# A change to a kernel

A Trainium2 kernel in raw Bass. Each change is traced through the code before it is run; then its result is given, and at the end why.

## The inputs

From the reference program:

~~~python
kernel_name = 'mk_gnn_ffn_d1_gnn_r8_190ec1'
~~~

The reference program's inputs, by name, type and shape:

~~~text
x: float32 [12500, 256]
src: int32 [212500]
dst: int32 [212500]
edge_weight: float32 [212500]
L0_gnn_W1: float32 [256, 256]
L0_gnn_W2: float32 [256, 256]
L0_gnn_gamma: float32 [256]
L0_gnn_beta: float32 [256]
L0_ffn_router_w: float32 [8, 256]
L0_ffn_w1: float32 [8, 256, 256]
L0_ffn_b1: float32 [8, 256]
L0_ffn_w2: float32 [8, 256, 256]
L0_ffn_b2: float32 [8, 256]
~~~

## The kernel

This version passes the check below. Parts that the changes do not touch are left out, as marked.

~~~python
import concourse.bass as bass
from concourse import mybir
from contextlib import ExitStack
F32 = mybir.dt.float32
FR = mybir.dt.float32r
BF16 = mybir.dt.bfloat16
I32 = mybir.dt.int32
U32 = mybir.dt.uint32
ALU = mybir.AluOpType
ACT = mybir.ActivationFunctionType
AX = mybir.AxisListType
N = 12500
F = 256
E = 212500
P = 128
R = 125
NB = N // R
PE_P = 125
EC = 1700
GC = 5
NG = EC // GC
# ... lines 22 to 37 left out
GB = 60
# ... lines 39 to 47 left out
BE = 2 * GE2
EIGHTH = GE2 // 8
PADN = 2048
STRIDE = KC * P
RMAX = PADN + (NB - 1) * STRIDE + KC * P
ZROW = RMAX + PADN + 8
NDUMP = 5
GFILL = 90
FILL0 = 10
MW = 16 * RW
VC = P + 4
WC = 96
XR = 4
SB = 4
SBS = [(b, SB) for b in range(0, NB - 2 * SB, SB)] + [(b, 2) for b in range(NB - 2 * SB, NB, 2)]
NS = len(SBS)
# ... lines 64 to 69 stand in the diff
NBB = 3
NDG = 4
PC = 4
PIECES = [(b, k, PC) for b in range(NB) for k in range(0, KM, PC)]
NU = len(PIECES)
EARLY = [(34, 32), (62, 60), (92, 88)]
HPH = [n for _, n in EARLY] + [NB]
SEQ = [(b, k) for p in range(4) for b in range(2) for k in range(p * PC, (PC, 2 * PC, 3 * PC, KC)[p])]
SEQ += [(b, k) for b in range(2, NB) for k in range(KC)]
FIRST = [2 * PC * p for p in range(4)]
WAT = [36 + 4 * q for q in range(2 * WP)]
MAINS = [o for o, (b, k) in enumerate(SEQ) if k < KM]
LR, HR, SRD = 8, 3, 4
GR, GRL, SR, HR2 = 12, 20, 12, 9
IOW = 6
LEAD = 5
# ... lines 86 to 89 left out
    def done(self, i):
        i.then_inc(self.s, 1)
        self.n += 1
# ... lines 93 to 118 left out
def l2_before(i, ex):
    return NEXP * pairs_before(i) + ex * (SBS[i][1] // 2)
def moe_order(chunks, first, up, down, end):
# ... lines 122 to 124 left out
    for t in range(NS + 2):
        flow[0] = chunks(t) if t < NS else iter(())
        nxt = first(t - 1, tick) if 1 <= t <= NS else iter(())
        if t >= 2:
            i = t - 2
            up(i, 0, tick)
            for ex in range(NEXP):
                if ex + 1 < NEXP:
# ... lines 133 to 142 left out
def build(nc, x, src, dst, ew, W1, W2, gamma, beta, rw, w1, b1, w2, b2, out, force=None):
# ... lines 144 to 147 left out
    msgd = nc.dram_tensor("msgd", (ZROW + 1, RW), F32, kind="Internal").ap()
    sbd = nc.dram_tensor("sbd", (1, G2 * GE2), BF16, kind="Internal").ap()
    loopd = [nc.dram_tensor(f"loopd{k}", (N, 1), F32, kind="Internal").ap() for k in range(2)]
    def msg_piece(b, k, n):
        r0 = PADN + b * STRIDE + k * P
        return msgd[r0:r0 + n * P, :].rearrange("(p k) r -> p (k r)", k=n)
    with ExitStack() as ctx:
        def sb(name, shape, dt=F32):
            return ctx.enter_context(nc.sbuf_tensor(name, shape, dt))
        def sem(name):
            return ctx.enter_context(nc.semaphore(name))
        ident = sb("ident", [P, P])
        iota_f = sb("iota_f", [P, P])
        iota_p = sb("iota_p", [P, 1])
        W1s = sb("W1s", [P, 2, F])
        W2s = sb("W2s", [P, 2, F])
# ... lines 164 to 170 stand in the diff
        psum = [ctx.enter_context(nc.psum_tensor(f"ps{i}", [P, 512], F32)) for i in range(8)]
        class Cut:
            def __init__(self, t):
                self.t, self.at, self.end = t, 0, t.shape[1]
            def __call__(self, n, p=P):
                a = self.at
                self.at += n
                assert self.at <= self.end, (self.at, self.end)
                return self.t[0:p, a:a + n]
        phase = ExitStack()
        A = Cut(phase.enter_context(nc.sbuf_tensor("A", [P, 34620], F32)))
        def half(n, p=P):
            return A((n + 1) // 2, p).bitcast(BF16)
        SBRF = [half(max(2 * G2 * JC, BE)) for i in range(3)]
        SBR = [t[:, 0:BE] for t in SBRF]
        CUMF = half(BE)
        CUM = [CUMF[0:NB], half(BE, NB)]
        vals = half(G2 * 7 * JC, JP)
        corr = half(G2 * JC, JP)
        VV = [half(VC * JC, JP) for i in range(2)]
        T1 = half(JC * JC, JP)
        tabP = half(2 * P, JP)
        tabT16 = half(JC * 2, JP)
        Em = half(JC * P, WC)
        identb = half(P)
        dlb = [half(WC) for i in range(2)]
        dlT = [half(P, WC) for i in range(2)]
        msg = [A(MW) for i in range(3)]
        A.at = A.at - 3 * MW
# ... lines 200 to 205 stand in the diff
        r0z = A(2 * G2)
        sbb = CUMF[0:G2, 0:GE2]
        inner = ExitStack()
        raw = Cut(inner.enter_context(nc.sbuf_tensor("raw", [P, 4 * GE2], F32)))
        rS, rD, rW, rB = (raw(GE2, G2) for i in range(4))
        inner.close()
        OHP = [phase.enter_context(nc.sbuf_tensor(f"OHP{i}", [JP, P * JC], BF16)) for i in range(2)]
        DT = [phase.enter_context(nc.sbuf_tensor(f"DT{i}", [P, 512], FR)) for i in range(8)]
        winH, winL = ([phase.enter_context(nc.sbuf_tensor(f"win{n}{i}", [P, F], FR)) for i in range(3)] for n in "HL")
        winR = [phase.enter_context(nc.sbuf_tensor(f"winR{i}", [P, F], F32)) for i in range(3)]
        wS = SBRF[0].bitcast(F32)[0:JP, 0:G2 * JC]
        sqS = SBRF[1].bitcast(F32)[0:JP, 0:G2 * JC]
        bS, eqS = (SBRF[2][0:JP, k * G2 * JC:(k + 1) * G2 * JC] for k in range(2))
        cut = Cut(tabT)
        ones = cut(P)
# ... lines 221 to 251 left out
        loopC, loopR = (winR[0][:, k * G2:(k + 1) * G2] for k in range(2))
        loopD = winR[1][0:G2 // 2, :].rearrange("p (h n) -> p h n", h=2)
        loopI = winR[2][0:G2 // 2, 0:2].bitcast(I32)
        idxI = [cut(4).bitcast(I32) for i in range(4)]
        cut.at = 3 * P
# ... lines 257 to 297 left out
        cut = Cut(X0)
# ... lines 299 to 302 left out
        raw = Cut(X0)
        raw.at = cut_d = cut.at
# ... lines 305 to 315 left out
        cst, padz, ld_src, ld_dst, ld_ew, st_sb = (sem(n) for n in ("cst", "padz", "ld_src", "ld_dst", "ld_ew", "st_sb"))
# ... lines 317 to 320 left out
        vio, vsum, flg, ld_W, ld_pre, pre_t, pre_c = (sem(n) for n in ("vio", "vsum", "flg", "ld_W", "ld_pre", "pre_t", "pre_c"))
        own_v, own_f, own_g = sem("own_v"), sem("own_f"), sem("own_g")
# ... lines 323 to 338 left out
        d2_tt, d2_tc, tsp, d2_lg, d2_k, rt_s, rt_e, rt_c = (sem(n) for n in ("d2_tt", "d2_tc", "tsp", "d2_lg", "d2_k", "rt_s", "rt_e", "rt_c"))
        d2_ct, d2_cc, d2_b2, d2_o2 = (sem(n) for n in ("d2_ct", "d2_cc", "d2_b2", "d2_o2"))
        l1s, gel, hhi, hlo, l2s, moe = (sem(n) for n in ("l1s", "gel", "hhi", "hlo", "l2s", "moe"))
        one_way = ExitStack()
        def sem_1(name):
            return one_way.enter_context(nc.semaphore(name))
# ... lines 345 to 357 left out
        def pool_begin(e):
            e.iota(iota_f[:, :].bitcast(I32), pattern=[[1, P]], base=0, channel_multiplier=0).then_inc(cst, 1)
            e.iota(iota_p[:, :].bitcast(I32), pattern=[[0, 1]], base=0, channel_multiplier=1).then_inc(cst, 1)
            e.memset(ident[:, :], 0.0).then_inc(cst, 1)
            e.memset(ones, 1.0).then_inc(cst, 1)
            e.wait_ge(cst, 4)
            e.affine_select(out=ident[:, :], in_=ident[:, :], compare_op=ALU.not_equal, fill=1.0,
                            base=0, pattern=[[-1, P]], channel_multiplier=1).then_inc(cst, 1)
            e.affine_select(out=lowT, in_=ones, compare_op=ALU.is_gt, fill=0.0,
                            base=0, pattern=[[1, P]], channel_multiplier=-1).then_inc(cst, 1)
            e.memset(zrow, 0.0).then_inc(cst, 1)
        def sp_begin(e):
# ... lines 370 to 381 left out
            e.wait_ge(cst, 7)
            for r0 in (0, RMAX):
                e.dma_start(msgd[r0:r0 + PADN, :].rearrange("(p k) r -> p k r", p=P),
                            zrow[:, 0:RW].rearrange("p (o r) -> p o r", o=1).broadcast_to([P, PADN // P, RW])).then_inc(fillm, 16)
            e.dma_start(msgd[RMAX + PADN:ZROW + 1, :], zrow[0:ZROW + 1 - RMAX - PADN, 0:RW]).then_inc(fillm, 16)
            for k in range(2):
                e.dma_start(loopd[k].rearrange("(p n) o -> p (n o)", p=R), zrow[0:R, 0:NB]).then_inc(fillm, 16)
            e.wait_ge(sbr, 1)
            e.dma_start(sbd.rearrange("o (g k) -> g (o k)", k=GE2), sbb).then_inc(st_sb, 16)
            load_x(XR)
            load_x(XR + 1)
            e.wait_ge(st_sb, 16)
            e.wait_ge(knd, 2)
            for k in range(3):
                load_blocks(e, k)
            for i in range(XR + 2, NX):
                load_x(i)
        def rows10(t, i):
            return t.rearrange("(p n) f -> p (n f)", n=NB)[:, i * XB * F:(i + 1) * XB * F]
        def load_blocks(e, k):
            e.dma_start(SBR[k % 3][0:112], sbd[:, k * BE:(k + 1) * BE].broadcast_to([112, BE])).then_inc(ld_sb[k % 3], 16)
# ... lines 403 to 409 stand in the diff
            e.dma_start(pre[20:36, :], rw.rearrange("e (k p) -> (e k) p", p=P)).then_inc(ld_pre, 16)
            for i in range(NX):
                e.wait_ge(ln_v, i + 1)
                e.activation(nrm[:, 0:XB], nrm[:, 0:XB], ACT.Sqrt).then_inc(ln_sq, 1)
                e.wait_ge(ln_ab, i + 1)
                for j in range(XB):
                    a = lnx[i % XR][:, j * F:(j + 1) * F]
                    e.activation(a, a, ACT.Identity, bias=nrm[:, XB + j:XB + j + 1], scale=nrm[:, j:j + 1]).then_inc(ln_h, 1)
                e.wait_ge(ln_h, XB * (i + 1))
                both(e, rows10(h1, i), lnx[i % XR], st_x[i % XR])
        def pe_begin(e):
            e.wait_ge(cst, 6)
            e.wait_ge(edg, 2)
            e.matmul(psum[7][:, 0:G2], ones[0:G2, 0:P], diag, start=True, stop=True).then_inc(r0t, 1)
            for w, raw_ in enumerate((rD, rS, rW, rB)):
                if w == 0:
# ... lines 426 to 428 left out
                for q in range(4):
# ... lines 430 to 432 left out
                    for j in range(4):
                        m = e.transpose(psum[k % 7][0:JP, j * G2:(j + 1) * G2],
                                        raw_[:, (4 * q + j) * JP:(4 * q + j + 1) * JP], ident[0:G2, 0:G2])
# ... lines 436 to 438 left out
            e.transpose(psum[7][:, 0:36], pre[:, :], ident[0:36, 0:36]).then_inc(pre_t, 1)
        def dve_begin(e, own):
# ... lines 441 to 447 left out
            e.wait_ge(cst, 1)
            own.done(e.tensor_copy(iota_f[:, :], iota_f[:, :].bitcast(I32)))
            e.wait_ge(cst, 2)
# ... lines 451 to 469 left out
            e.tensor_copy(sbb, rB).then_inc(sbr, 1)
            own.done(e.tensor_scalar(r0f, rD[:, 0:1], float(N - P), None, ALU.min))
            ready()
            e.wait_ge(cst, 6)
            e.tensor_scalar(diag, ident[0:G2, 0:G2], r0f, None, ALU.mult).then_inc(edg, 1)
            e.tensor_scalar(rD, rD, r0f, -64.0, ALU.subtract, ALU.add).then_inc(edg, 1)
            e.wait_ge(edg, 3)
            own.done(e.tensor_reduce(viol[0:G2, 0:1], rD, AX.X, ALU.max))
            own.done(e.tensor_reduce(viol[0:G2, 1:2], rD, AX.X, ALU.min))
            ready()
            own.done(e.tensor_scalar(viol[0:G2, 0:1], viol[0:G2, 0:1], 63.0, None, ALU.is_gt))
            own.done(e.tensor_scalar(viol[0:G2, 1:2], viol[0:G2, 1:2], -64.0, None, ALU.is_lt))
        def dve_constants(e, own):
            def ready():
                e.wait_ge(own_v, own.n)
# ... lines 485 to 490 stand in the diff
            own.done(e.tensor_scalar(low4, lowT, 4.0, None, ALU.mult))
            own.done(e.tensor_copy(identb, ident[:, :]))
            own.done(e.tensor_scalar(tabP.rearrange("p (q l) -> p q l", l=2),
                                     iota_f[0:JP, :].rearrange("p (q o) -> p q o", o=1).broadcast_to([JP, P, 2]), 4.0, None, ALU.mult))
            own.done(e.tensor_copy(tabT16.rearrange("p (t l) -> p t l", l=2),
                                   i16[0:JP].rearrange("p (t o) -> p t o", o=1).broadcast_to([JP, JC, 2])))
            own.done(e.tensor_scalar(sb1, iota_p[0:NB, :].broadcast_to([NB, 2]), float(STRIDE), None, ALU.mult))
            own.done(e.tensor_scalar(pm, iota_p[:, :], 4.0, None, ALU.mult))
            own.done(e.memset(base[:, 0:1], 0.0))
            own.done(e.memset(r0z, 0.0))
            own.done(e.tensor_scalar(c2p, iota_p[:, :], 16.0, 2.0, ALU.is_lt, ALU.mult))
            own.done(e.tensor_scalar(cm1, iota_p[:, :], 16.0, -1.0, ALU.is_ge, ALU.mult))
            own.done(e.tensor_scalar(nb1, iota_p[:, :], -64.0, None, ALU.add))
            own.done(e.tensor_scalar(t1e, iota_f[0:WC, :], -64.0, None, ALU.add))
            own.done(e.tensor_scalar(mske, i16[0:WC], 0.0, None, ALU.mult))
# ... lines 506 to 518 left out
            for k in range(2):
                S = rhsS[k].rearrange("p (s v) -> p s v", v=WC)
                own.done(e.tensor_tensor(S[:, :, 3], sb1, S[:, :, 2], ALU.subtract))
# ... lines 522 to 526 left out
        def dve_values(e, own):
# ... lines 528 to 559 left out
            own.done(e.tensor_tensor(w3, w3, V4[:, :, :, 4, :], ALU.subtract))
            ready()
            own.done(e.tensor_tensor(V4[:, :, :, 2, :], q3, V4[:, :, :, 1, :], ALU.subtract))
            own.done(e.tensor_copy(V4[:, :, :, 5, :], w3))
            ready()
            e.tensor_tensor(V4[:, :, :, 6, :], w3, V4[:, :, :, 5, :], ALU.subtract).then_inc(knd, 1)
            e.wait_ge(knd, 2)
        def dve_norm(e, own, i):
            a = lnx[i % XR]
            e.wait_ge(ld_x[i % XR], 32 * (i // XR + 1))
            if i:
                e.wait_ge(ln_ab, i)
            for j in range(XB):
                own.done(e.bn_stats(stats[:, 6 * j:6 * j + 6], a[:, j * F:(j + 1) * F]))
            e.wait_ge(own_v, own.n)
            for j in range(XB):
                own.done(e.bn_aggr(mv[:, 2 * j:2 * j + 2], stats[:, 6 * j:6 * j + 6]))
            e.wait_ge(own_v, own.n)
            if i:
                e.wait_ge(ln_h, XB * i)
            e.tensor_scalar(nrm[:, 0:XB], mv3[:, :, 1], EPS, None, ALU.add).then_inc(ln_v, 1)
            e.wait_ge(ln_sq, i + 1)
            own.done(e.reciprocal(nrm[:, 0:XB], nrm[:, 0:XB]))
            e.wait_ge(own_v, own.n)
            e.scalar_tensor_tensor(nrm[:, XB:2 * XB], mv3[:, :, 0], -1.0, nrm[:, 0:XB], ALU.mult, ALU.mult).then_inc(ln_ab, 1)
        def dve_weights(e):
            e.wait_ge(pre_t, 1)
            e.tensor_copy(gbT[:, :], psum[7][:, 0:4]).then_inc(pre_c, 1)
            e.tensor_copy(b1T[:, :, :].rearrange("p e m -> p (e m)"), psum[7][:, 4:20]).then_inc(pre_c, 1)
            e.tensor_copy(rwT[:, :, :], psum[7][:, 20:36].rearrange("p (e k) -> p k e", k=2)).then_inc(pre_c, 1)
            e.wait_ge(pre_c, 3)
        def h1_stored(e):
            for k in range(XR):
                e.wait_ge(st_x[k], 32 * len(range(k, NX, XR)))
        def dve_sums(e, own, k):
            B, C = SBR[k % 3][0:NB], CUM[k % 2]
            e.wait_ge(ld_sb[k % 3], 16 * (k // 3 + 1))
            own.done(e.tensor_scalar(B, B, iota_p[0:NB, :], None, ALU.is_equal))
            if k >= 2:
                e.wait_ge(selr, k - 1)
            B4, C4 = (t.rearrange("p (s q k) -> p s q k", s=2, q=8) for t in (B, C))
            e.wait_ge(own.s, own.n)
            own.done(e.tensor_tensor(C4[:, :, 0:4, :], B4[:, :, 0:8:2, :], B4[:, :, 1:8:2, :], ALU.add))
            e.wait_ge(own.s, own.n)
            own.done(e.tensor_tensor(C4[:, :, 4:6, :], C4[:, :, 0:4:2, :], C4[:, :, 1:4:2, :], ALU.add))
            e.wait_ge(own.s, own.n)
            own.done(e.tensor_tensor(C4[:, :, 6, :], C4[:, :, 4, :], C4[:, :, 5, :], ALU.add))
        def dve_counts(e, own, k):
            C = CUM[k % 2]
            C4 = C.rearrange("p (s q k) -> p s q k", s=2, q=8)
# ... lines 610 to 613 left out
            n = C.rearrange("p (s k) -> p s k", s=2)[:, :, GE2 - 1]
# ... lines 615 to 619 left out
        def dve_cells(e, own, k):
            B, C = SBR[k % 3][0:NB], CUM[k % 2]
# ... lines 622 to 624 left out
            B4, C4 = (t.rearrange("p (s q k) -> p s q k", s=2, q=8) for t in (B, C))
# ... lines 626 to 631 left out
            own.done(e.scalar_tensor_tensor(uT, base[:, g_], float(PADN), cbT[:, g_], ALU.add, ALU.subtract))
            e.wait_ge(own.s, own.n)
            own.done(e.scalar_tensor_tensor(S[:, :, 1], cbT[:, g_], -1.0, S[:, :, 0], ALU.add, ALU.subtract))
            own.done(e.tensor_scalar(S[:, :, 4], uT, 0.0, None, ALU.max))
            e.wait_ge(own.s, own.n)
            e.scalar_tensor_tensor(S[:, :, 5], uT, 0.0, S[:, :, 4], ALU.max, ALU.subtract).then_inc(rhsr, 1)
        def dve_slots(e, own, k):
# ... lines 639 to 646 left out
            own.done(e.tensor_tensor(posI, posI, corr[:, 2 * k * JC:2 * (k + 1) * JC], ALU.subtract))
# ... lines 648 to 654 left out
        def dve_place(e, own, g):
            s_ = slice((g % 2) * JC, (g % 2 + 1) * JC)
            V = VV[g % 2].rearrange("p (h c l) -> p h c l", h=8, l=2)
# ... lines 658 to 727 left out
        def pe_select(e, k, s_):
            B, C = SBR[k % 3], CUM[k % 2]
# ... lines 730 to 733 left out
            for j in range(JC):
# ... lines 735 to 737 left out
                m = e.matmul(psum[0][0:JP, o:o + WC], C[:, at:at + JP], one_, start=False, stop=True)
            if s_ == 1:
                m.then_inc(selr, 1)
        def pe_place(e, g):
            O = OHP[g % 2][:, :].rearrange("p (h q l) -> p h q l", q=P, l=2)
            V = VV[g % 2].rearrange("p (h c l) -> p h c l", h=8, l=2)
# ... lines 744 to 809 left out
        def act_messages(e):
            def nodes(g):
# ... lines 812 to 814 left out
                e.activation(dlb[g % 2][:, 0:48], psum[1][:, 0:48], ACT.Copy).then_inc(dlc, 1)
            def turned(g):
# ... lines 817 to 819 left out
                e.activation(dlT[g % 2], psum[1][0:WC, 2 * P:3 * P], ACT.Copy).then_inc(dtc, 1)
# ... lines 821 to 857 left out
        def pool_messages(e):
            def split(g):
                e.wait_ge(ld_w[g % 3], 16 * (g // 3 + 1))
                if g >= 3:
                    e.wait_ge(exq, 8 * (g - 2))
                e.tensor_copy(winH[g % 3][:, :], winR[g % 3][:, :]).then_inc(wsl, 1)
                e.wait_ge(wsl, 2 * g + 1)
                e.tensor_tensor(winL[g % 3][:, :], winR[g % 3][:, :], winH[g % 3][:, :].bitcast(F32), ALU.subtract).then_inc(wsl, 1)
# ... lines 866 to 868 left out
            split(0)
            split(1)
            for g in range(G2):
                if g + 2 < G2:
                    split(g + 2)
# ... lines 874 to 889 left out
        def sp_messages(e):
# ... lines 891 to 894 left out
            def window(g):
# ... lines 896 to 900 left out
                e.dma_start(winR[g % 3][:, :], h1[bass.ds(v[0], P), :]).then_inc(ld_w[g % 3], 16)
            def fill(b):
                r0 = PADN + b * STRIDE + FROW
                e.dma_start(msgd[r0:r0 + STRIDE - FROW, :].rearrange("(p k) r -> p (k r)", k=4), zrow[0:(STRIDE - FROW) // 4]).then_inc(fillm, 16)
# ... lines 905 to 926 left out
        def dve_tails(e, own):
# ... lines 928 to 944 left out
            own.done(e.tensor_tensor(groups(tailO), first, first[:, :, 0:1].broadcast_to([P, NT, TB]), ALU.subtract))
            own.done(e.tensor_tensor(groups(tailD), groups(tailP[:, 1:NB + 1]), first[:, :, 0:1].broadcast_to([P, NT, TB]), ALU.subtract))
            ready()
            own.done(e.tensor_reduce(tailW, tailD[0:1, :], AX.X, ALU.max))
            own.done(e.tensor_tensor(tailV, tailV, tailO, ALU.subtract))
# ... lines 950 to 953 left out
            own.done(e.scalar_tensor_tensor(tailI, tailO, iota_p[:, :], tailI, ALU.is_le, ALU.subtract))
# ... lines 955 to 965 left out
        def dve_verdict(e, own):
# ... lines 967 to 978 left out
            own.done(e.tensor_tensor(tmpv, base[:, 1:G2 + 1], base[:, 0:G2], ALU.subtract))
# ... lines 980 to 986 left out
            own.done(e.tensor_tensor(tmpv[:, 0:G2 - 2], ceT[:, 0:G2 - 2], cbT[:, 1:G2 - 1], ALU.subtract))
# ... lines 988 to 992 left out
            own.done(e.tensor_tensor(tmpv[0:1, 0:G2 - 2], starts[:, 2:G2], starts[:, 0:G2 - 2], ALU.subtract))
# ... lines 994 to 1024 left out
        def pe_verdict(e):
            e.wait_ge(vio, 1)
            for i, t in enumerate((loopC, loopR)):
                for k in range(2):
                    m = e.transpose(psum[1][0:G2 // 2, (2 * i + k) * P:(2 * i + k + 1) * P], t[:, k * G2 // 2:(k + 1) * G2 // 2], ident[:, :])
# ... lines 1030 to 1035 left out
            e.transpose(psum[0][0:R, 128:128 + NB], loopT[0], ident[0:NB, 0:NB]).then_inc(vsum, 1)
        def pe_dense1_y(e, i, aT):
            b0, n = SBS[i]
            for k in range(2):
# ... lines 1040 to 1043 left out
                for j in range(n):
                    m = e.transpose(psum[q][:, j * R:(j + 1) * R], acc[0:R, (b0 + j) * F + k * P:(b0 + j) * F + (k + 1) * P], ident[0:R, 0:R])
# ... lines 1046 to 1056 left out
        def act_dense1_y(e, i, aT):
# ... lines 1058 to 1060 left out
            for k in range(2):
                e.wait_ge(d1_tr, 2 * i + k + 1)
                e.activation(aT[:, k * 512:k * 512 + n * R], psum[2 + (4 * i + k) % 6][:, 0:n * R], ACT.Copy).then_inc(d1_cp, 1)
            for m_ in range(2):
                e.wait_ge(d1_mm, 2 * i + m_ + 1)
                e.activation(acc[:, b0 * F + m_ * n * R:b0 * F + (m_ + 1) * n * R], psum[2 + (4 * i + 2 + m_) % 6][:, 0:n * R],
                             ACT.Copy).then_inc(d1_y, 1)
# ... lines 1068 to 1099 left out
        def pe_bn(e, aT):
            e.wait_ge(d1_y, 2 * NS)
            for i, (b0, n) in enumerate(SBS):
                e.wait_ge(d1_h, 2 * (i + 1))
                for h in range(0, n, 2):
# ... lines 1105 to 1107 left out
                    for j in range(h, h + 2):
                        for m_ in range(2):
                            at = (j - h) * F + m_ * P
                            m = e.transpose(psum[w % 8][0:R, at:at + P], aT[i % 2][:, m_ * 512 + j * R:m_ * 512 + (j + 1) * R], ident[:, :])
# ... lines 1112 to 1132 left out
        class Read:
            def __init__(self, stack):
                def st(name, n, dt=F32):
                    return stack.enter_context(nc.sbuf_tensor(name, [P, n], dt))
# ... lines 1137 to 1140 left out
                self.low = [st(f"low{i}", PC * RW, FR) for i in range(LR)]
                self.tailL = [st(f"tailL{i}", RW, FR) for i in range(2)]
                self.tailH = [st(f"tailH{i}", F, FR) for i in range(2)]
                self.tailS = [st(f"tailS{i}", R, FR) for i in range(2)]
                self.mH = [st(f"mH{i}", PC * F, FR) for i in range(HR)]
                self.S = [st(f"S{i}", PC * R, FR) for i in range(SRD)]
# ... lines 1147 to 1175 left out
        def act_read(e, B):
            def high(u):
# ... lines 1178 to 1190 left out
                e.activation(H, L3[:, :, 0:F], ACT.Copy).then_inc(r_hi, 1)
            def tail(j):
# ... lines 1193 to 1195 left out
                e.activation(B.tailH[j % 2][:, :], B.tail[j % 2][:, 0:F], ACT.Copy).then_inc(t_hi, 1)
# ... lines 1197 to 1206 left out
        def pool_read(e, B):
# ... lines 1208 to 1215 left out
            for u, (b, k, n) in enumerate(PIECES):
# ... lines 1217 to 1220 left out
                if not whole(u):
                    e.wait_ge(r_hi, split_upto(u, whole))
                    terms_free(e, u, r_mm)
                    e.tensor_tensor(Lo[:, 0:1, :], L3[:, 0:1, 0:F], H[:, 0:1, :].bitcast(F32), ALU.subtract).then_inc(r_lop, 1)
# ... lines 1225 to 1230 left out
        def dve_read(e, B, own):
# ... lines 1232 to 1234 left out
            def parts(u):
# ... lines 1236 to 1246 left out
                e.tensor_tensor(Lo[:, 1:n, :], L3[:, 1:n, 0:F], H[:, 1:n, :].bitcast(F32), ALU.subtract).then_inc(r_lo, 1)
            def tail(j):
# ... lines 1249 to 1253 left out
                e.tensor_tensor(B.tailL[j % 2][:, 0:F], T[:, 0:F], B.tailH[j % 2][:, :].bitcast(F32), ALU.subtract).then_inc(t_sel, 1)
# ... lines 1255 to 1304 left out
                    e.wait_ge(r_add, b)
                    pe_dense1_y(e, STARTS[b] - 1, B.aT[0])
            e.wait_ge(r_add, NB)
            pe_dense1_y(e, NS - 1, B.aT[0])
        class Last:
            def __init__(self, stack):
                def split(name, n):
                    return stack.enter_context(nc.sbuf_tensor(name, [P, n], FR))
                cut = Cut(stack.enter_context(nc.sbuf_tensor("X1", [P, 8200], F32)))
                self.Zb = [cut(1024, R) for i in range(4)]
                self.wH, self.wL = ([split(f"w{j}{p}", 4096) for j in (1, 2)] for p in "HL")
                self.tH, self.tL = ([split(f"t{j}{p}", 1024) for j in (1, 2)] for p in "HL")
                self.hH, self.hL = ([split(f"h{j}{p}", 1024) for j in (1, 2)] for p in "HL")
                self.stage = cut(4096)
                cut.at -= 4096
                self.zT = cut(1024)
# ... lines 1321 to 1327 stand in the diff
                self.S2 = [split(f"s2{i}", R) for i in range(SR)]
                self.iota = stack.enter_context(nc.sbuf_tensor("iota6", [P, R // 5 * IOW], F32))
                self.gH = [split(f"gH{i}", F) for i in range(HR2)]
                self.gL = [split(f"gL{i}", F) for i in range(HR2)]
                self.tailH, self.tailL = ([split(f"gt{p}{i}", F) for i in range(2)] for p in "HL")
                self.tailG = [t[:, :].bitcast(F32) for t in self.tailL]
            def Z(self, i):
                return self.Zb[i % 4][:, 0:SBS[i][1] * F]
        def bank(i, name, k=0):
            z = SBS[i][1] // 2
            return psum[6 + ({"tr": 0, "z": 2, "tt": 2 + z, "lg": 4 + z, "ct": 5 + z, "b2": 6 + z}[name] + k) % 2]
        def nothing(*a):
            return iter(())
        def landed(c):
            return 16 * (c // GRL + 1 + (G2 if c % GRL >= GRL - 2 else 0))
        def pool_last(e, B):
# ... lines 1344 to 1369 left out
        def dve_prepare(e, B, o):
# ... lines 1371 to 1376 left out
            if k == KM:
                j = b // TB
                if b % TB == 0:
                    e.wait_ge(t_hi, NT + j + 1)
                    e.scalar_tensor_tensor(B.tailL[j % 2][:, :], B.tailG[j % 2], tab3[:, NMF + j, 2:3], B.tailH[j % 2][:, :].bitcast(F32),
                                           ALU.mult, ALU.subtract).then_inc(t_sel, 1)
            elif not whole2(c):
# ... lines 1384 to 1386 left out
                e.scalar_tensor_tensor(B.gL[c % HR2][:, :], B.G[c % GRL], tab3[:, m, 2:3], B.gH[c % HR2][:, :].bitcast(F32),
                                       ALU.mult, ALU.subtract).then_inc(g_lo, 1)
# ... lines 1389 to 1430 left out
        def sp_last(e, B, zsrc):
# ... lines 1432 to 1434 left out
            e.dma_start(B.stage.rearrange("p (e k f) -> p e k f", e=NEXP, k=2), w1.rearrange("e (k p) f -> p e k f", p=P)).then_inc(ld_ex, 16)
            rows(0, B.Zb[0], zsrc, ld_z[0])
            e.wait_ge(wsp, 2 * WP)
            e.dma_start(B.stage.rearrange("p (e k f) -> p e k f", e=NEXP, k=2), w2.rearrange("e (k p) f -> p e k f", p=P)).then_inc(ld_ex, 16)
            e.wait_ge(wsp, 4 * WP)
            rows(0, B.xt, x, ld_xt)
            for t in range(1, NS + 2):
# ... lines 1442 to 1447 left out
                if t >= 2:
                    b0, n = SBS[t - 2]
                    e.wait_ge(moe, 2 * l2_before(t - 2, NEXP))
# ... lines 1451 to 1453 left out
        def pe_last(e, B, gathered):
# ... lines 1455 to 1459 left out
            def first(i, tick):
                b0, n = SBS[i]
                Zs, C, TT = B.Z(i), B.comb[i % 2], B.tT
# ... lines 1463 to 1468 left out
                for k in range(2):
                    for j in range(n):
                        m = e.transpose(bank(i, "tr", k)[:, j * R:(j + 1) * R], Zs[:, j * F + k * P:j * F + (k + 1) * P], ident[0:R, 0:R])
# ... lines 1472 to 1475 left out
                for h in range(0, n, 2):
                    for j in range(h, h + 2):
                        for k in range(2):
                            m = e.matmul(bank(i, "z", h // 2)[0:R, (j - h) * F:(j - h + 1) * F],
# ... lines 1480 to 1487 left out
                for k in range(2):
                    for j in range(n):
                        m = e.transpose(bank(i, "tt", k)[:, j * R:(j + 1) * R], Zs[:, j * F + k * P:j * F + (k + 1) * P], ident[0:R, 0:R])
                    m.then_inc(d2_tt, 1)
                tick()
                yield
                e.wait_ge(tsp, i + 1)
                for j in range(n):
                    for k in range(2):
                        m = e.matmul(bank(i, "lg")[0:R, j * 8:j * 8 + 8], TT[:, k * 512 + j * R:k * 512 + (j + 1) * R], rwT[:, k, :],
                                     start=k == 0, stop=k == 1)
                m.then_inc(d2_lg, 1)
                tick()
                tick()
                tick()
# ... lines 1503 to 1515 stand in the diff
            def up(i, ex, tick):
                n = SBS[i][1]
                H, L = B.tH[i % 2], B.tL[i % 2]
                if ex == 0:
                    e.wait_ge(tsp, i + 1)
                    e.wait_ge(wsp, 4 * WP)
                for m_ in range(2):
                    q = 2 * (NEXP * i + ex) + m_
                    if q >= 2:
                        e.wait_ge(hlo, q - 1)
                    s_ = 0
                    for wt, t in ((B.wH[0], H), (B.wL[0], H), (B.wH[0], L)):
                        for k in range(2):
                            at = ex * 512 + k * F + m_ * P
                            m = e.matmul(psum[2 + q % 2][:, 0:n * R], wt[:, at:at + P], t[:, k * 512:k * 512 + n * R], start=s_ == 0, stop=s_ == 5)
# ... lines 1531 to 1535 left out
            def down(i, ex, tick):
                n = SBS[i][1]
                H, L = B.hH[ex % 2], B.hL[ex % 2]
                e.wait_ge(hhi, 2 * (NEXP * i + ex + 1))
                e.wait_ge(hlo, 2 * (NEXP * i + ex + 1))
# ... lines 1541 to 1556 left out
        def act_last(e, B, gathered):
# ... lines 1558 to 1566 left out
            def first(i, tick):
# ... lines 1568 to 1571 left out
                for k in range(2):
# ... lines 1573 to 1575 left out
                    e.activation(B.zT[:, k * 512:k * 512 + n * R], bank(i, "tr", k)[:, 0:n * R], ACT.Copy).then_inc(d2_cp, 1)
# ... lines 1577 to 1586 left out
                for k in range(2):
# ... lines 1588 to 1593 left out
                    e.activation(TT[:, c_], bank(i, "tt", k)[:, 0:n * R], ACT.Copy).then_inc(d2_tc, 1)
                    e.activation(B.tH[i % 2][:, c_], bank(i, "tt", k)[:, 0:n * R], ACT.Copy).then_inc(d2_tc, 1)
                e.wait_ge(d2_k, 2 * (i + 1))
                for j in range(n):
                    c_ = slice(j * F, (j + 1) * F)
                    m = e.activation(B.Z(i)[:, c_], B.xt[:, c_], ACT.Identity, bias=v[:, 24 + j:25 + j], scale=v[:, 20 + j:21 + j])
                m.then_inc(d2_o, 1)
                tick()
                yield
                p8 = rt[:, 8:8 + 8 * n]
                e.wait_ge(rt_s, i + 1)
                e.activation(p8, p8, ACT.Exp).then_inc(rt_e, 1)
                tick()
                tick()
                tick()
                yield
# ... lines 1610 to 1616 stand in the diff
            def up(i, ex, tick):
                n = SBS[i][1]
                for m_ in range(2):
                    q = 2 * (NEXP * i + ex) + m_
                    tick()
                    tick()
                    f = psum[2 + q % 2][:, 0:n * R]
                    e.wait_ge(l1s, q + 1)
                    e.activation(f, f, ACT.Gelu, bias=b1T[:, ex, m_:m_ + 1]).then_inc(gel, 1)
                    e.wait_ge(gel, q + 1)
                    if q >= 4:
                        o = NEXP * i + ex - 1
                        e.wait_ge(l2s, l2_before(o // NEXP, o % NEXP))
                    e.activation(B.hH[ex % 2][:, m_ * 512:m_ * 512 + n * R], f, ACT.Copy).then_inc(hhi, 1)
            def down(i, ex, tick):
                for j in range(SBS[i][1]):
                    tick()
            moe_order(chunks, first, up, down, nothing)
        def dve_last(e, B, own, gathered):
            def weights(q):
# ... lines 1637 to 1640 left out
                e.tensor_tensor(B.wL[j][:, c_], B.stage[:, c_], B.wH[j][:, c_].bitcast(F32), ALU.subtract).then_inc(wsp, 1)
# ... lines 1642 to 1663 left out
            def first(i, tick):
                b0, n = SBS[i]
                Zs, X, C, rt = B.Z(i), B.xt, B.comb[i % 2], B.rt
# ... lines 1667 to 1670 left out
                for h in range(0, n, 2):
                    e.wait_ge(d2_z, pairs_before(i) + h // 2 + 1)
                    e.tensor_tensor(X[:, h * F:(h + 2) * F], X[:, h * F:(h + 2) * F], bank(i, "z", h // 2)[0:R, :], ALU.add).then_inc(d2_x1, 1)
# ... lines 1674 to 1689 left out
                for j in range(n):
                    m = e.tensor_scalar(Zs[:, j * F:(j + 1) * F], X[:, j * F:(j + 1) * F], v[:, 2 * j:2 * j + 1], v[:, 16 + j:17 + j],
                                        ALU.subtract, ALU.mult)
# ... lines 1693 to 1701 left out
                for k in range(2):
                    c_ = slice(k * 512, k * 512 + n * R)
                    m = e.tensor_tensor(B.tL[i % 2][:, c_], bank(i, "tt", k)[:, 0:n * R], B.tH[i % 2][:, c_].bitcast(F32), ALU.subtract)
# ... lines 1705 to 1707 left out
                L = bank(i, "lg")[0:R, 0:8 * n].rearrange("p (b e) -> p b e", e=8)
# ... lines 1709 to 1717 left out
                e.tensor_tensor(p8, L, wide(r(0)), ALU.subtract).then_inc(rt_s, 1)
# ... lines 1719 to 1729 left out
                for j in range(n):
                    own.done(e.max_index(ix[:, 8 * j:8 * j + 8], m8[:, j, :], p8[:, j, :]))
                tick()
                e.wait_ge(own.s, own.n)
                own.done(e.tensor_copy(rt[:, 128:128 + 8 * n], ix))
                own.done(e.tensor_tensor(r(0), m8[:, :, 0], m8[:, :, 1], ALU.add))
                e.wait_ge(own.s, own.n)
                own.done(e.tensor_scalar(r(0), r(0), 1e-12, None, ALU.max))
                e.wait_ge(own.s, own.n)
                own.done(e.reciprocal(r(4), r(0)))
                e.wait_ge(own.s, own.n)
                own.done(e.tensor_tensor(m8, m8, wide(r(4)), ALU.mult))
                e.wait_ge(own.s, own.n)
                g0, g1 = r(168, 8), r(208, 8)
                for j in range(n):
# ... lines 1745 to 1751 stand in the diff
                e.wait_ge(d2_o, i + 1)
                for h in range(0, n, 2):
                    e.wait_ge(d2_b2, pairs_before(i) + h // 2 + 1)
                    e.tensor_tensor(Zs[:, h * F:(h + 2) * F], Zs[:, h * F:(h + 2) * F], bank(i, "b2", h // 2)[0:R, :], ALU.add).then_inc(d2_o2, 1)
                    tick()
            def up(i, ex, tick):
                n = SBS[i][1]
                for m_ in range(2):
                    q = 2 * (NEXP * i + ex) + m_
                    c_ = slice(m_ * 512, m_ * 512 + n * R)
                    tick()
                    tick()
                    if q >= 4:
                        o = NEXP * i + ex - 1
                        e.wait_ge(l2s, l2_before(o // NEXP, o % NEXP))
                    e.wait_ge(hhi, q + 1)
                    e.tensor_tensor(B.hL[ex % 2][:, c_], psum[2 + q % 2][:, 0:n * R], B.hH[ex % 2][:, c_].bitcast(F32), ALU.subtract).then_inc(hlo, 1)
            def down(i, ex, tick):
                n = SBS[i][1]
                C, Zs = B.comb[i % 2], B.Z(i)
# ... lines 1772 to 1775 left out
                for h in range(0, n, 2):
# ... lines 1777 to 1780 left out
                    for j in range(h, h + 2):
                        a = Zs[:, j * F:(j + 1) * F]
                        e.scalar_tensor_tensor(a, psum[4 + q % 2][0:R, (j - h) * F:(j - h + 1) * F], C[:, 8 * j + ex:8 * j + ex + 1], a,
# ... lines 1784 to 1810 left out
        def pe_general_edges(e):
            for w, raw_ in enumerate((eB, eD, eS, eW)):
# ... lines 1813 to 1818 left out
                for t in range(TG):
# ... lines 1820 to 1822 left out
                    for j in range(GC):
                        m = e.transpose(psum[k % 8][0:PE_P, j * PG:(j + 1) * PG],
                                        raw_[:, t * GE + j * PE_P:t * GE + (j + 1) * PE_P], ident[0:PG, 0:PG])
# ... lines 1826 to 1844 left out
        def dve_general_edges(e, own):
# ... lines 1846 to 1889 left out
            for i in range(EC // CG):
# ... lines 1891 to 1899 left out
                while nb < 6 and min(GB * (nb + 1), NG) - 1 <= last:
                    g0, g1 = GB * nb, min(GB * (nb + 1), NG)
                    if g1 == NG:
# ... lines 1903 to 1905 left out
                    e.tensor_copy(c2[:, :, g0:g1], psum[1 + nb][0:HI, 0:(g1 - g0) * LO].rearrange("p (g l) -> p l g", l=LO)).then_inc(c2c, 1)
# ... lines 1907 to 1911 left out
            own.done(e.tensor_tensor(gb, cum, cnt, ALU.subtract))
            ready()
        def pe_general_slots(e):
            def rank(g):
# ... lines 1916 to 1918 left out
                bank = psum[g % 3][0:PE_P, 0:GC * NB].rearrange("p (c b) -> p c b", b=NB)
# ... lines 1920 to 1923 left out
                e.matmul(bank, ones[0:NB, 0:PE_P], dg[g % NDG].rearrange("p (o b) -> p o b", o=1).broadcast_to([NB, GC, NB]),
                         start=True, stop=False)
                for j in range(GC - 1):
                    e.matmul(bank[:, j + 1:GC, :], onesb[0:PE_P, 0:PE_P],
                             Bv[:, c0 + j:c0 + j + 1, :].broadcast_to([PE_P, GC - 1 - j, NB]), start=False, stop=False)
                e.matmul(bank, lowb[0:PE_P, 0:PE_P], Bv[:, c0:c0 + GC, :], start=False, stop=True).then_inc(rnk, 1)
            for g in range(NG):
                rank(g)
        def dve_general_slots(e, own):
            def rank(g):
# ... lines 1934 to 1945 left out
                e.tensor_scalar(dg[g % NDG], ident[0:NB, 0:NB], gb[:, g:g + 1], None, ALU.mult).then_inc(dgs, 1)
            def slots(g):
                r = g % 4
                A_, Bb, C = posA[:, 0:GC], posA[:, GC:2 * GC], posA[:, 2 * GC:3 * GC]
# ... lines 1950 to 1962 left out
                own.done(e.tensor_single_scalar(C, A_, 7, op=ALU.logical_shift_right))
# ... lines 1964 to 1966 left out
                e.scalar_tensor_tensor(gposI[:, r * GC:(r + 1) * GC], Bb, float(NCOL), C, ALU.mult, ALU.add).then_inc(gslt, 1)
# ... lines 1968 to 2079 left out
                if c < CH:
                    o = a * CH + c
                    if c >= GSR or a:
                        e.wait_ge(ga_mm, o - GSR + 1 if c >= GSR else a * CH)
                    e.tensor_scalar(gS[c % GSR], iota_f[:, 0:R], gtab3[:, c, 1:2], gtab3[:, c, 2:3], ALU.is_equal, ALU.mult).then_inc(ga_sel, 1)
                if c >= LAG:
                    add(c - LAG)
            e.wait_ge(ga_add, (a + 1) * CH)
        inner.close()
        stack = ExitStack()
        RB = Read(stack)
        stack.close()
        phase.close()
        stack = ExitStack()
        LB = Last(stack)
        stack.close()
# ... lines 2096 to 2102 stand in the diff
                ordered(e)
            with e.Else():
                general(e)
        def quiet(e, add_sem, n):
            for p in range(4):
                h2_stored(e, p)
            e.wait_ge(d1_bt, pairs_before(NS))
            e.wait_ge(add_sem, n)
        block = ctx.enter_context(nc.Block())
        @block.sync
        def _(e):
            sp_begin(e)
            sp_messages(e)
            def ordered(e):
                sp_read(e, RB)
                sp_rows(e)
# ... lines 2119 to 2136 left out
                act_last(e, LB, True)
            def general(e):
                e.wait_ge(ga_add, CH)
                for i in range(NS):
                    act_dense1_y(e, i, g_aT[0])
                act_bn(e, g_aT)
                e.wait_ge(st_z, 32 * NS)
                act_last(e, LB, False)
            branch(e, ordered, general)
        @block.vector
        def _(e):
            own = Own(own_v)
            dve_begin(e, own)
            for i in range(NX):
                if i == 1:
                    dve_constants(e, own)
                if i == 3:
                    dve_values(e, own)
                if i == 5:
                    dve_weights(e)
                dve_norm(e, own, i)
                dve_messages_begin(e, own, i)
            dve_messages(e, own)
            dve_verdict(e, own)
            def ordered(e):
                own = Own(own_f)
                dve_read(e, RB, own)
                dve_bn(e, own)
                e.wait_ge(r_tab, NU + NT)
                e.tensor_copy(tab3[:, 0:2 * KM, 0].bitcast(I32), tab3[:, 0:2 * KM, 0]).then_inc(idxr, 1)
                dve_rows(e)
                e.tensor_copy(tab3[:, 2 * KM:, 0].bitcast(I32), tab3[:, 2 * KM:, 0]).then_inc(idxr, 1)
                dve_last(e, LB, own, True)
            def general(e):
                own = Own(own_g)
                dve_general_edges(e, own)
                dve_general_base(e, own)
                dve_general_slots(e, own)
                dve_general_map(e, own)
# ... lines 2176 to 2239 left out
~~~

## The check

Each version is built for the chip and then run in the instruction-level simulator with its race detector on. The run must end, and the outputs must be finite and agree with the reference within bounds. A version can fail by a data race, a semaphore race, a deadlock, NaN or inf, wrong values, a read of memory that it has not written, or a refusal by the build. The simulator fills memory that was never written with NaN and refuses most reads of bytes that still belong to an earlier tile.

## Change 1, to the kernel above

~~~diff
--- before.py
+++ after.py
@@ -64,6 +64,7 @@
 STARTS = {b: i for i, (b, n) in enumerate(SBS)}
 ROWS = {3: 0, 7: 4, 11: 8, 14: 12, 18: 15, 21: 19, NS - 1: 22}
 NEXP = 8
+CK = 64 + NEXP
 EPS = 1e-05
 PR = 8
 RL = 8
@@ -164,7 +165,7 @@
         gbT = sb("gbT", [P, 4])
         rwT = sb("rwT", [P, 2, NEXP])
         b1T = sb("b1T", [P, NEXP, 2])
-        b2s = sb("b2s", [NEXP, F])
+        b2x = sb("b2x", [CK, F], FR)
         pre = sb("pre", [36, P])
         small = sb("small", [P, 1068])
         tabT = sb("tabT", [P, max(3 * NCF, 5160)])
@@ -200,6 +201,7 @@
         lnx = [A(XB * F, R) for i in range(XR)]
         A.at = A.at - XR * XB * F + 3 * MW
         zrow = A(4 * RW)
+        b2r = VV[1].bitcast(F32)[:, 0:F]
         cbT, ceT = A(G2, NB), A(G2, NB)
         base = A(G2 + 1, NB)
         tmpv = A(G2, NB)
@@ -403,7 +405,8 @@
         def act_begin(e):
             e.dma_start(W1s[:, :, :], W1.rearrange("(k p) f -> p k f", p=P)).then_inc(ld_W, 16)
             e.dma_start(W2s[:, :, :], W2.rearrange("(k p) f -> p k f", p=P)).then_inc(ld_W, 16)
-            e.dma_start(b2s[:, :], b2).then_inc(ld_W, 16)
+            for r in (0, 32, 64):
+                e.dma_start(b2r[r:r + NEXP, :], b2).then_inc(ld_W, 16)
             e.dma_start(pre[0:2, :], gamma.rearrange("(m p) -> m p", p=P)).then_inc(ld_pre, 16)
             e.dma_start(pre[2:4, :], beta.rearrange("(m p) -> m p", p=P)).then_inc(ld_pre, 16)
             e.dma_start(pre[4:20, :], b1.rearrange("e (m p) -> (e m) p", p=P)).then_inc(ld_pre, 16)
@@ -485,6 +488,15 @@
             i16 = iota_f[:, 0:JC]
             for t in (rhsS[0], rhsS[1], nrb, one_, dlb[0], dlb[1]):
                 own.done(e.memset(t, 0.0))
+            e.wait_ge(ld_W, 80)
+            e.wait_ge(cst, 7)
+            own.done(e.tensor_copy(b2x[:, :], zrow[0:CK, 0:F]))
+            e.wait_ge(own.s, own.n)
+            for r in (0, 32, 64):
+                own.done(e.tensor_copy(b2x[r:r + NEXP, :], b2r[r:r + NEXP, :]))
+            e.wait_ge(own.s, own.n)
+            own.done(e.tensor_tensor(b2x[64:CK, :], b2r[64:CK, :], b2x[64:CK, :].bitcast(F32), ALU.subtract))
+            e.wait_ge(own.s, own.n)
             for t in VV:
                 own.done(e.memset(t.rearrange("p (h c l) -> p h c l", h=8, l=2)[:, :, VC - 1:VC, :], 0.0))
             own.done(e.tensor_copy(onesb, ones))
@@ -1321,7 +1333,8 @@
                 self.xt = cut(1024, R)
                 self.tT = cut(1024)
                 self.comb = [cut(32, R) for _ in range(2)]
-                self.cT = cut(512, NEXP)
+                self.cT = split("cT", 512)[0:CK, :]
+                self.comb3 = cut(SB * CK, R).rearrange("p (b c) -> p b c", c=CK)
                 self.rt = cut(256, R)
                 gcut = Cut(stack.enter_context(nc.sbuf_tensor("G1", [P, (GRL - 2) * F], F32)))
                 self.G = [gcut(F) for i in range(GRL - 2)] + [W1s[:, k, :] for k in range(2)]
@@ -1503,13 +1516,13 @@
                 yield
                 e.wait_ge(rt_c, i + 1)
                 for j in range(n):
-                    m = e.transpose(bank(i, "ct")[0:8, j * R:(j + 1) * R], C[:, 8 * j:8 * j + 8], ident[0:R, 0:R])
+                    m = e.transpose(bank(i, "ct")[0:CK, j * R:(j + 1) * R], B.comb3[:, j, :], ident[0:R, 0:R])
                 m.then_inc(d2_ct, 1)
                 yield
                 e.wait_ge(d2_cc, i + 1)
                 for h in range(0, n, 2):
                     for j in range(h, h + 2):
-                        m = e.matmul(bank(i, "b2", h // 2)[0:R, (j - h) * F:(j - h + 1) * F], B.cT[:, j * R:(j + 1) * R], b2s[:, :],
+                        m = e.matmul(bank(i, "b2", h // 2)[0:R, (j - h) * F:(j - h + 1) * F], B.cT[:, j * R:(j + 1) * R], b2x[:, :],
                                      start=True, stop=True)
                     m.then_inc(d2_b2, 1)
                     tick()
@@ -1610,7 +1623,7 @@
                 e.wait_ge(d2_ct, i + 1)
                 if i:
                     e.wait_ge(d2_b2, pairs_before(i))
-                e.activation(B.cT[:, 0:n * R], bank(i, "ct")[0:8, 0:n * R], ACT.Copy).then_inc(d2_cc, 1)
+                e.activation(B.cT[:, 0:n * R], bank(i, "ct")[0:CK, 0:n * R], ACT.Copy).then_inc(d2_cc, 1)
                 yield
                 for h in range(0, n, 2):
                     tick()
@@ -1745,7 +1758,18 @@
                     own.done(e.tensor_scalar(g0[:, j, :], iota_f[0:R, 0:8], ixf[:, j, 0:1], m8[:, j, 0:1], ALU.is_equal, ALU.mult))
                     own.done(e.tensor_scalar(g1[:, j, :], iota_f[0:R, 0:8], ixf[:, j, 1:2], m8[:, j, 1:2], ALU.is_equal, ALU.mult))
                 e.wait_ge(own.s, own.n)
-                e.tensor_tensor(C[:, 0:8 * n].rearrange("p (b e) -> p b e", e=8), g0, g1, ALU.add).then_inc(rt_c, 1)
+                C3, c8 = B.comb3, C[:, 0:8 * n].rearrange("p (b e) -> p b e", e=8)
+                own.done(e.tensor_tensor(c8, g0, g1, ALU.add))
+                e.wait_ge(own.s, own.n)
+                if i:
+                    e.wait_ge(d2_ct, i)
+                else:
+                    own.done(e.memset(C3, 0.0))
+                    e.wait_ge(own.s, own.n)
+                own.done(e.tensor_copy(C3[:, 0:n, 0:8].bitcast(FR), c8))
+                own.done(e.tensor_copy(C3[:, 0:n, 64:72].bitcast(FR), c8))
+                e.wait_ge(own.s, own.n)
+                e.tensor_tensor(C3[:, 0:n, 32:40].bitcast(FR), c8, C3[:, 0:n, 0:8], ALU.subtract).then_inc(rt_c, 1)
                 tick()
                 yield
                 yield
@@ -2096,7 +2120,7 @@
         def branch(e, ordered, general):
             e.wait_ge(flg, 1)
             e.wait_ge(pre_c, 3)
-            e.wait_ge(ld_W, 48)
+            e.wait_ge(ld_W, 80)
             v = nc.values_load(flagI, engines=[e.engine], min_val=0, max_val=1,
                                skip_runtime_bounds_check_because="a minimum with 1 of a count")
             with e.If(v == 0):
~~~

### Trace

1. The hunks in order.
- `CK = 64 + NEXP` = 72.
- `b2s [8,F]` F32 becomes `b2x [72,F]` FR; per-partition bytes stay at 1024.
- `b2r` is an F32 view of `VV[1]`, columns 0..255.
- `act_begin`: one b2 DMA becomes three, into `b2r` rows 0, 32 and 64, all on `ld_W`.
- `dve_constants`: waits `ld_W` 80 and `cst` 7, then fills `b2x`.
- `Last`: `cT` leaves X1 for its own FR tensor; `comb3`, 288 columns, enters X1.
- PE: the transpose now takes `comb3[:, j, :]`, 72 columns, into bank "ct"; the matmul contracts 72 rows.
- ACT: the copy covers 72 rows.
- DVE: `comb3` is built, with a `d2_ct` wait; `rt_c` moves to the last instruction.
- `branch`: the `ld_W` wait goes from 48 to 80.

2. Is the arithmetic still the product? `b2x` rows 0..7 and 32..39 are b2 rounded to FR (bH). Rows 64..71 first get bH, then `b2r[64:CK] - b2x[64:CK]`, which is bL. `comb3` columns 0..7 and 64..71 are cH; 32..39 are `c8 - C3[:, 0:n, 0:8]`, which is cL. The sum over 72 rows is cH·bH + cL·bH + cH·bL. Only cL·bL is lost, which is second order. The gap rows 8..31 and 40..63 are zero in `b2x` from zrow and in `comb3` from the memset. The values are right.

3. Do the `b2r` bytes hold b2 when read? Shape first: `VV` is `half(VC * JC, JP)`, with VC = 132. The constant region copies JC columns, and four rounds of four transposes imply JC = 16, so there are 2112 bf16 = 1056 fp32 columns against 256 needed. JP is defined out of sight. It must exceed 71, and G2 groups on at most 128 partitions must cover 212500 edges with 16·JP each, so JP is at least 104. Rows 64..71 exist. The DMAs come first in `act_begin`; `raw` and its successors are separate tensors, and `lnx` overlays only the three `msg` areas. The visible DVE writer of VV before `dve_values` is the memset of the padding column, which follows the last `e.wait_ge(own.s, own.n)` of the new block. Only rows that were loaded are read.

4. Is `ld_W` 80 reachable and unambiguous? W1, W2 and three b2 loads give 5·16 = 80, the full total. The Trainium skill's page on DMA warns that partial counts over DMAs in flight together on one semaphore do not prove that any one of them has landed; 80 is every increment, so all five have landed. No ACT wait precedes the issues. `zrow` is the seventh `cst` increment: two iotas, two memsets, two affine_selects, then zrow. Waiting for 7 covers it. `zrow[0:72, 0:256]` lies inside 4·RW columns. DVE blocks here on nothing that depends on DVE.

5. Same-engine hazards in the `b2x` block. The zero copy is followed by a wait on own; the three copies by another; the in-place subtraction by a third. The two SBUF inputs of the subtraction both start at partition 64, so the quadrant rule for VectorE is met. The outputs are FR, so the matmul operand is written in its own dtype.

6. Does PE see `b2x` finished? PE's `branch` waits `pre_c` 3. Those increments come from `dve_weights` at i == 5, issued after DVE's wait on own in `dve_constants` at i == 1. That closes the order.

7. X1 space: Zb 4096; stage to 8192, then back to 4096; zT 5120; xt 6144; tT 7168; comb 7232; comb3 7520; rt 7776. The limit is 8200, so it fits. `comb3` and `rt` overlay the stage. They are written in the routing of `first(0)`, which needs `xt`; SP loads it after `wsp` 4·WP, so both splits have finished reading the stage.

8. SBUF total. `Last` in bytes: X1 32800; w 65536; t 16384; h 16384; cT 2048; G1 18·1024 = 18432; S2 12·500 = 6000, or 6144 padded to 32; iota6 150·4 = 600, padded 608; gH and gL 18432; tails 4096. The padded sum is 180864. Base: 512 + 512 + 32 + 2048 + 2048 + 32 + 64 + 64 + 1024 + 512 + 4288 (small) + 20640 (tabT, if 3·NCF stays below 5160) = 31776. Total 212640 against about 212,800. About 200 bytes remain. This is tight, and a persistent tensor in omitted lines would break it; no printed line shows one. The earlier version stood at 210592.

9. Moved addresses. `cT` shifts G1, S2, gH and later buffers up by 2048 bytes over dead Read buffers. `quiet` waits for `d1_bt`, the adds and the h2 stores. Whether early gathers run before that is in lines left out; a shift away from the lower allocations is not shown to collide with anything.

10. `comb3` over trips. i = 0: `c8` written, own waited; memset of all 288 columns, own waited; two copies into disjoint columns, own waited; the cL write increments `rt_c` to 1. PE waits `rt_c` 1 and transposes. The two cH copies are complete because DVE waited before issuing the last instruction. i = 1: `e.wait_ge(d2_ct, 1)` means PE has finished the reads of trip 0. A middle trip i = 10 waits for 10. The last trips have n = 2 and touch only j = 0, 1, and PE reads only those. PE issues trip i−1's transpose before trip i's logits, on which `rt_s` depends, so there is no cycle.

11. `C`: `comb` is still written by DVE and read by DVE in `down`. The write is now waited through own, before `rt_c`. PE no longer reads it, which removes a dependence.

12. PSUM and operands. The ct output is `[0:72, 500]` fp32, within one 2 KiB bank. The transpose input is F32 [125, 72] with an F32 ident. ACT reads 72 written rows and writes `cT` FR [72, 500], guarded by `d2_b2` against the previous matmuls. The matmul has FR on both sides, K = 72, 125 stationary columns (R, as with `S`), and N = 256 into half a bank. Bank reuse is unchanged, since bank "ct" and its waits keep their places.

13. Weighing. No definite fault was found. The leftover risks are the SBUF total, about 200 bytes under the limit, and unseen users of `VV[1]` or of `ld_W`. The riskiest new access is DVE rewriting `comb3` while PE may still transpose it, and `e.wait_ge(d2_ct, i)` closes it. The forecast is that the version passes.

Verdict before the run: it passes the check (chance of passing: 79 in 100).

### Result

The version passed the check. It also gave the right result on a Trainium2 chip.

## Why change 1 passed

A near version failed with a data race:

~~~text
RaceCondition: Single-core race (core 0)
WRITE(raw) without proper synchronization with prior op WRITE(winR0) that updates ld_W to 48, but this WRITE only waited on ld_W >= 0. The prior op is SDMA packets on HWDGE queue of Activation (qActDynamicHW) engines 0,1,2,3,4,5,6,7 (#2 on engine 0).
Prior Instruction I-3214 : ACT DMACopy out=[dt.float32@winR0_set:[[256, 8], [1, 256]]] in=[dt.float32@in_L0_ffn_b2_set:[[256, 8], [1, 256]]] queue=qActDynamicHW mode=Copy oob_is_err=True cce_op=AluOpType.bypass single_packet=False ant_dge_precooked=True  update:S[ld_W]+=16
[cut]
~~~

From that version to this one (the hunks that bear on the fault; one other is left out):

~~~diff
--- before.py
+++ after.py
@@ -202,4 +202,5 @@
         A.at = A.at - XR * XB * F + 3 * MW
         zrow = A(4 * RW)
+        b2r = VV[1].bitcast(F32)[:, 0:F]
         cbT, ceT = A(G2, NB), A(G2, NB)
         base = A(G2 + 1, NB)
@@ -406,5 +407,5 @@
             e.dma_start(W2s[:, :, :], W2.rearrange("(k p) f -> p k f", p=P)).then_inc(ld_W, 16)
             for r in (0, 32, 64):
-                e.dma_start(winR[0][r:r + NEXP, :], b2).then_inc(ld_W, 16)
+                e.dma_start(b2r[r:r + NEXP, :], b2).then_inc(ld_W, 16)
             e.dma_start(pre[0:2, :], gamma.rearrange("(m p) -> m p", p=P)).then_inc(ld_pre, 16)
             e.dma_start(pre[2:4, :], beta.rearrange("(m p) -> m p", p=P)).then_inc(ld_pre, 16)
@@ -488,4 +489,13 @@
             for t in (rhsS[0], rhsS[1], nrb, one_, dlb[0], dlb[1]):
                 own.done(e.memset(t, 0.0))
+            e.wait_ge(ld_W, 80)
+            e.wait_ge(cst, 7)
+            own.done(e.tensor_copy(b2x[:, :], zrow[0:CK, 0:F]))
+            e.wait_ge(own.s, own.n)
+            for r in (0, 32, 64):
+                own.done(e.tensor_copy(b2x[r:r + NEXP, :], b2r[r:r + NEXP, :]))
+            e.wait_ge(own.s, own.n)
+            own.done(e.tensor_tensor(b2x[64:CK, :], b2r[64:CK, :], b2x[64:CK, :].bitcast(F32), ALU.subtract))
+            e.wait_ge(own.s, own.n)
             for t in VV:
                 own.done(e.memset(t.rearrange("p (h c l) -> p h c l", h=8, l=2)[:, :, VC - 1:VC, :], 0.0))
@@ -585,18 +595,9 @@
             e.wait_ge(own_v, own.n)
             e.scalar_tensor_tensor(nrm[:, XB:2 * XB], mv3[:, :, 0], -1.0, nrm[:, 0:XB], ALU.mult, ALU.mult).then_inc(ln_ab, 1)
-        def dve_weights(e, own):
+        def dve_weights(e):
             e.wait_ge(pre_t, 1)
             e.tensor_copy(gbT[:, :], psum[7][:, 0:4]).then_inc(pre_c, 1)
             e.tensor_copy(b1T[:, :, :].rearrange("p e m -> p (e m)"), psum[7][:, 4:20]).then_inc(pre_c, 1)
             e.tensor_copy(rwT[:, :, :], psum[7][:, 20:36].rearrange("p (e k) -> p k e", k=2)).then_inc(pre_c, 1)
-            e.wait_ge(ld_W, 80)
-            e.wait_ge(cst, 7)
-            own.done(e.tensor_copy(b2x[:, :], zrow[0:CK, 0:F]))
-            e.wait_ge(own.s, own.n)
-            for r in (0, 32, 64):
-                own.done(e.tensor_copy(b2x[r:r + NEXP, :], winR[0][r:r + NEXP, :]))
-            e.wait_ge(own.s, own.n)
-            own.done(e.tensor_tensor(b2x[64:CK, :], winR[0][64:CK, :], b2x[64:CK, :].bitcast(F32), ALU.subtract))
-            e.wait_ge(own.s, own.n)
             e.wait_ge(pre_c, 3)
         def h1_stored(e):
~~~

The easiest place to break is the staging memory for b2, since three ACT DMAs write it at kernel start. In the near version the target was `winR[0]`. That tensor is created after `inner.close()` gave back the space of `raw`, so its bytes lie under the edge rows held there. The message pairs WRITE(winR0), the DMA that brings `ld_W` to 48, with a WRITE(raw) that "only waited on ld_W >= 0". With 16 each for W1 and W2, 48 is the first of the three b2 loads. The second instruction is not named; it is likely an edge load or a DVE edit of `raw`.

Here `b2r = VV[1].bitcast(F32)[:, 0:F]` lies in `A`, which is allocated before `raw` and held open with it, so the two are disjoint.

The new home needs an early read. The padding memset on `VV` hits bf16 columns 262 and 263 for h = 0, which is fp32 column 131 of `b2r`, and `dve_place` takes `VV[g % 2]` as its `V` later. The conversion now stands before that memset, behind `e.wait_ge(ld_W, 80)` (all five loads) and `e.wait_ge(cst, 7)`, and ends in `e.wait_ge(own.s, own.n)`. The rule, that a write over the bytes of an ACT DMA's write needs a wait, comes from the message; the overlay comes from the code.

The trace in hindsight. The forecast was right. Step 3 decided it: it placed `b2r` in `A`, apart from `raw`, and put the padding memset after the conversion's last wait. Step 4 closed the load count, 5·16 = 80. The last step ranked `comb3` as the riskiest access, while the near run shows the staging place was. Step 8 recounts to 212640 bytes with about 200 left, but it rests on an assumed padding; the pass settles only that the build fits. Steps 3 and 9 also leaned on left-out users of `VV[1]` and of the shifted buffers; the simulator run found no race there, and the chip run gave the right result.

To carry over. When a load issued at kernel start is staged in borrowed memory, check which tensors were allocated and closed before the borrowed one, and that the staged bytes are consumed before their owner's first write, padding memsets included.
